# A change to a kernel

A Trainium2 kernel in raw Bass. Each change is traced through the code before it is run; then its result is given, and at the end why.

## The inputs

The reference program's inputs, by name, type and shape:

~~~text
L0_attn_a_x: float32 [4, 1024, 128]
L0_attn_a_w_qkv: float32 [384, 128]
L0_attn_a_w_fc: float32 [128, 128]
L0_attn_a_b_fc: float32 [128]
L0_attn_a_gamma: float32 [128]
L0_attn_a_beta: float32 [128]
L0_attn_b_Wq: float32 [128, 1024]
L0_attn_b_Wk: float32 [128, 512]
L0_attn_b_Wv: float32 [128, 512]
L0_attn_b_Wo: float32 [1024, 128]
L0_ffn_gate_w: float32 [128, 8]
L0_ffn_w1: float32 [8, 128, 512]
L0_ffn_w2: float32 [8, 512, 128]
~~~

## The kernel

This version passes the check below. Parts that the changes do not touch are left out, as marked.

~~~python
import concourse.bass as bass
from concourse import mybir
from contextlib import ExitStack
F32 = mybir.dt.float32
F16 = mybir.dt.float16
BF16 = mybir.dt.bfloat16
U32 = mybir.dt.uint32
ALU = mybir.AluOpType
ACT = mybir.ActivationFunctionType
AX_X = mybir.AxisListType.X
P = 128
B, S = 4, 1024
T = S // P
# ... lines 14 to 16 left out
E = 8
FC = 4
CAP = 2 * S // E
CH = CAP // P
ROWS = E * B
SCALE = float(P) ** -0.5
EPS = 1e-5
ONE = 8
WS = 64.0
class Steps:
    def __init__(self, sem):
        self.sem, self.base, self.n, self.outer = sem, ONE, 0, []
    @property
    def at(self):
        return self.base + self.n
    def step(self, instruction, n=1):
        instruction.then_inc(self.sem, n)
        self.n += n
        return self.at
    def expect(self, n=1):
        self.n += n
        return self.at
# ... lines 39 to 41 left out
    def leave(self, rounds):
        base, n, per = self.outer.pop()
        assert self.n == per, (self.sem, self.n)
        self.base, self.n = base, n + rounds * per
def flat(ap):
    return ap.rearrange("p a b -> p (a b)")
class Net:
# ... lines 49 to 51 left out
    def sb(self, ctx, name, shape, dt=F32):
        self.n += 1
        return ctx.enter_context(self.nc.sbuf_tensor(f"{name}_{self.n}", shape, dt))
    def ps(self, ctx, name, shape, dt=F32):
        self.n += 1
        return ctx.enter_context(self.nc.psum_tensor(f"{name}_{self.n}", shape, dt))
    def sem(self, ctx, name):
        self.n += 1
        return ctx.enter_context(self.nc.semaphore(f"{name}_{self.n}"))
    def makers(self, ctx):
        self.stage_sems = []
        def sem(name, swdge=False):
            if swdge:
                return self.sem(ctx, name)
            self.stage_sems.append(self.sem(ctx, name))
            return self.stage_sems[-1]
        return (lambda *a: self.sb(ctx, *a)), (lambda *a: self.ps(ctx, *a)), sem
    def raise_sems(self):
        with self.nc.Block() as block:
            @block.sync
            def _(sp):
                for s in self.stage_sems:
                    sp.sem_inc(s, ONE)
def load_stage(net, d):
# ... lines 76 to 85 left out
    with ExitStack() as tmp:
# ... lines 87 to 90 left out
        with nc.Block() as block:
            @block.sync
            def _(sp):
                for k in parts:
                    sp.dma_start(raw[k][:], d[k]).then_inc(s_raw[k], 16)
                x_tiles = d["x"].rearrange("(t p) c -> p t c", p=P)
                n = 0
                for b in range(B):
                    sp.dma_start(net.x[:, b * T:(b + 1) * T, :], x_tiles[:, b * T:(b + 1) * T, :]).then_inc(s_rest, 16)
                    n += 16
                for k in plain:
                    sp.dma_start(net.w[k][:], d[k]).then_inc(s_rest, 16)
                    n += 16
                sp.wait_ge(s_rest, n)
            @block.scalar
            def _(act):
                for k in parts:
                    act.wait_ge(s_raw[k], 16)
                    nc.scalar.activation(net.hi[k][:], raw[k][:], ACT.Copy, scale=WS).then_inc(s_hi, 1)
            @block.vector
            def _(dve):
                for i, k in enumerate(parts):
                    dve.wait_ge(s_raw[k], 16)
                    dve.wait_ge(s_hi, i + 1)
                    nc.vector.scalar_tensor_tensor(net.lo[k][:], raw[k][:], WS, net.hi[k][:], ALU.mult, ALU.subtract)
def norm_stats(nc, dve, done, sem_var, sem_std, stats, work, mean, rstd, src, n, loop):
    loop(n, lambda i, k: nc.vector.bn_stats(stats[:, bass.ds(i, 1), :].rearrange("p a b -> p (a b)"), src(i)))
    dve.wait_ge(done.sem, done.at)
# ... lines 119 to 123 left out
    dve.wait_ge(done.sem, done.at)
    done.step(nc.vector.tensor_scalar(mean, total, 0.5, None, op0=ALU.mult))
    done.step(nc.vector.tensor_tensor(sq, diff, diff, ALU.mult))
    dve.wait_ge(done.sem, done.at)
    done.step(nc.vector.tensor_scalar(sq, sq, 0.25, EPS, op0=ALU.mult, op1=ALU.add))
    dve.wait_ge(done.sem, done.at)
    sem_var.step(nc.vector.scalar_tensor_tensor(var, var, 1.0 / P, sq, ALU.mult, ALU.add))
    dve.wait_ge(sem_std.sem, sem_std.expect())
    done.step(nc.vector.reciprocal(rstd, var))
    dve.wait_ge(done.sem, done.at)
# ... lines 134 to 142 left out
def attention_a(net):
    nc, w = net.nc, net.w
    with ExitStack() as ctx:
        sb, ps, sem = net.makers(ctx)
# ... lines 147 to 161 left out
        psT = ps("psT", [P, S])
        psS = [ps(f"psS{i}", [P, S]) for i in range(2)]
        psC = ps("psC", [P, 512])
        s_var, s_std = sem("var"), sem("std")
        s_dve, s_pool = sem("dve"), sem("pool")
# ... lines 167 to 172 left out
        with nc.Block() as block:
            @block.tensor
            def _(pe):
                pe.matmul(psC[:, 0:P], w["wq_a"][:], w["wk_a"][:], start=True, stop=True).then_inc(s_g, 1)
                with pe.Fori(0, B) as b:
# ... lines 178 to 184 left out
                    pe.matmul(psC[:, P:P + 1], w["wv_aT"][:], xsum[:], start=True, stop=True).then_inc(s_v, 1)
                    pe.wait_ge(s_vb, ONE + b + 1)
                    pe.matmul(psC[:, 2 * P:3 * P], vsum_b[:], w["wfc_T"][:], start=True, stop=True).then_inc(s_c, 1)
                    pe.wait_ge(s_xhi, ONE + b + 1)
                    pe.wait_ge(s_xlo, ONE + b + 1)
                    for c in range(2):
                        cols = slice(c * 512, (c + 1) * 512)
                        for i, (l, r) in enumerate(((g_hi, xT_hi), (g_hi, xT_lo), (g_lo, xT_hi))):
                            last = pe.matmul(psT[:, cols], l[:], r[:, cols], start=(i == 0), stop=(i == 2))
# ... lines 194 to 196 left out
                    for t in range(T):
                        pe.wait_ge(s_exp, ONE + b * T + t - 1) if t >= 1 else pe.wait_ge(s_exp, ONE + b * T)
                        rows = slice(t * P, (t + 1) * P)
                        for c in range(2):
                            cols = slice(c * 512, (c + 1) * 512)
                            for i, (l, r) in enumerate(((qg_hi, xT_hi), (qg_hi, xT_lo), (qg_lo, xT_hi))):
                                last = pe.matmul(psS[t % 2][:, cols], l[:, rows], r[:, cols],
                                                 start=(i == 0), stop=(i == 2))
                        last.then_inc(s_s, 1)
            @block.vector
            def _(dve):
# ... lines 208 to 210 left out
                done.step(nc.vector.scalar_tensor_tensor(g_lo[:], psC[:, 0:P], WS, g_hi[:], ALU.mult, ALU.subtract))
                stats_of_x(net, dve, done, var, std, stats, work, mean[:], rstd[:])
                hvar, hstd = Steps(s_hvar), Steps(s_hstd)
                with dve.Fori(0, B) as b:
# ... lines 215 to 218 left out
                    for t in range(T):
                        i = b * T + t
                        nc.vector.tensor_scalar(xs[:, t, :], net.x[:, bass.ds(i, 1), :].rearrange("p a b -> p (a b)"),
                                                mean[:, bass.ds(i, 1)], rstd[:, bass.ds(i, 1)],
                                                op0=ALU.subtract, op1=ALU.mult).then_inc(s_xs, 1)
                    dve.wait_ge(s_xT, ONE + b + 1)
                    nc.vector.reduce_sum(xsum[:], psT[:], AX_X).then_inc(s_xsum, 1)
                    dve.wait_ge(s_xhi, ONE + b + 1)
                    dve.wait_ge(s_s, ONE + b * T)
                    nc.vector.tensor_tensor(xT_lo[:], psT[:], xT_hi[:], ALU.subtract).then_inc(s_xlo, 1)
                    dve.wait_ge(s_v, ONE + b + 1)
                    done.step(nc.vector.tensor_copy(vsum[:], psC[:, P:P + 1]))
                    dve.wait_ge(done.sem, done.at)
                    nc.vector.tensor_copy(vsum_b[:], vsum[:].to_broadcast([P, P])).then_inc(s_vb, 1)
                    dve.wait_ge(s_c, ONE + b + 1)
                    done.step(nc.vector.tensor_copy(crow[:], psC[:, 2 * P:3 * P]))
                    dve.wait_ge(s_qg, ONE + b + 1)
                    dve.wait_ge(s_qghi, ONE + b + 1)
                    nc.vector.tensor_tensor(qg_lo[:], psT[:], qg_hi[:], ALU.subtract).then_inc(s_qglo, 1)
                    for t in range(T):
                        dve.wait_ge(s_s, ONE + b * T + t + 1)
                        done.step(nc.vector.reduce_max(nmax[:, t:t + 1], psS[t % 2][:], AX_X, negate=True))
                        dve.wait_ge(done.sem, done.at)
                        nc.vector.tensor_scalar(nbias[:, t:t + 1], nmax[:, t:t + 1], SCALE / WS, None,
                                                op0=ALU.mult).then_inc(s_nb, 1)
                    dve.wait_ge(s_exp, ONE + (b + 1) * T)
                    done.step(nc.vector.reciprocal(rinv[:], rowsum[:]))
                    dve.wait_ge(done.sem, done.at)
                    done.step(nc.vector.tensor_tensor(wsum[:], rinv[:], rowsum[:], ALU.mult))
                    dve.wait_ge(done.sem, done.at)
                    for t in range(T):
                        done.step(nc.vector.scalar_tensor_tensor(h[:, t, :], crow[:], wsum[:, t:t + 1], xs[:, t, :],
                                                                 ALU.mult, ALU.add))
                    dve.wait_ge(done.sem, done.at)
                    done.step(nc.vector.tensor_tensor(h[:], h[:], w["bfc"][:, None, :].to_broadcast([P, T, P]), ALU.add))
                    dve.wait_ge(done.sem, done.at)
# ... lines 255 to 259 left out
                    dve.wait_ge(s_pool, ONE + 3 * b)
                    for t in range(T):
                        nc.vector.tensor_scalar(hn[:, t, :], h[:, t, :], hmean[:, t:t + 1], hrstd[:, t:t + 1],
                                                op0=ALU.subtract, op1=ALU.mult).then_inc(s_hn, 1)
                    for steps in (done, hvar, hstd):
                        steps.leave(B)
            @block.scalar
            def _(act):
                act.wait_ge(s_g, ONE + 1)
                nc.scalar.activation(g_hi[:], psC[:, 0:P], ACT.Copy, scale=WS).then_inc(s_ghi, 1)
                act.wait_ge(s_var, ONE + 1)
                nc.scalar.activation(work[:, 2, :], work[:, 2, :], ACT.Sqrt).then_inc(s_std, 1)
                with act.Fori(0, B) as b:
                    act.wait_ge(s_xsum, ONE + b + 1)
                    act.wait_ge(s_s, ONE + b * T)
                    nc.scalar.activation(xT_hi[:], psT[:], ACT.Copy).then_inc(s_xhi, 1)
                    act.wait_ge(s_qg, ONE + b + 1)
                    nc.scalar.activation(qg_hi[:], psT[:], ACT.Copy).then_inc(s_qghi, 1)
                    for t in range(T):
                        act.wait_ge(s_nb, ONE + b * T + t + 1)
                        if t >= 2:
                            act.wait_ge(s_exp, ONE + b * T + t - 1)
                        else:
                            act.wait_ge(s_exp, ONE + b * T)
                        nc.scalar.activation(prob[:, t % 2, :], psS[t % 2][:], ACT.Exp, bias=nbias[:, t:t + 1],
                                             scale=SCALE / WS, accum_out=rowsum[:, t:t + 1]).then_inc(s_exp, 1)
                    act.wait_ge(s_hvar, ONE + b + 1)
                    nc.scalar.activation(hwork[:, 2, :], hwork[:, 2, :], ACT.Sqrt).then_inc(s_hstd, 1)
            @block.gpsimd
            def _(pool):
                with pool.Fori(0, B) as b:
                    rows = net.x[:, bass.ds(b * T, T), :]
                    pool.wait_ge(s_hn, ONE + (b + 1) * T)
                    nc.gpsimd.tensor_tensor(hn[:], hn[:], w["gamma"][:, None, :].to_broadcast([P, T, P]), ALU.mult).then_inc(s_pool, 1)
                    pool.wait_ge(s_pool, ONE + b * 3 + 1)
                    nc.gpsimd.tensor_tensor(hn[:], hn[:], w["beta"][:, None, :].to_broadcast([P, T, P]), ALU.add).then_inc(s_pool, 1)
                    pool.wait_ge(s_pool, ONE + b * 3 + 2)
                    nc.gpsimd.tensor_tensor(rows, rows, hn[:], ALU.add).then_inc(s_pool, 1)
def ffn(net, xn_dram, out=None):
    with ExitStack() as ctx:
        idx = net.sb(ctx, "idx", [P, CH, ROWS], U32)
        token = net.sb(ctx, "token", [P, CH, ROWS])
        weight = net.sb(ctx, "weight", [P, CH, ROWS])
        ffn_route(net, xn_dram, idx, token, weight)
        ffn_experts(net, xn_dram, idx, token, weight, out)
def ffn_route(net, xn_dram, idx, token, weight):
    nc, w = net.nc, net.w
# ... lines 307 to 312 stand in the diff
        sb, ps, sem = net.makers(ctx)
        stats, work = sb("stats", [P, NT, 6]), sb("work", [P, 4, NT])
        mean, rstd = sb("mean", [P, NT]), sb("rstd", [P, NT])
        xs = [sb(f"xs{i}", [P, T, P]) for i in range(2)]
        xT = [sb(f"xT{i}", [P, S]) for i in range(2)]
# ... lines 318 to 340 stand in the diff
        with nc.Block() as block:
            @block.sync
            def _(sp):
                for b in range(B):
                    sp.wait_ge(s_xs, ONE + (b + 1) * T)
                    sp.dma_start(xn_tiles[:, b * T:(b + 1) * T, :], xs[b % 2][:]).then_inc(s_xn[b % 2], 16)
                for i in range(2):
                    sp.wait_ge(s_xn[i], ONE + 16 * B // 2)
            @block.tensor
            def _(pe):
                for b in range(B):
                    pe.wait_ge(s_xs, ONE + (b + 1) * T)
                    if b >= 2:
                        pe.wait_ge(s_xTs, ONE + b - 1)
                    for t in range(T):
                        last = pe.transpose(psT[b % 2][:, t * P:(t + 1) * P], xs[b % 2][:, t, :], w["ident"][:])
                    last.then_inc(s_xT, 1)
                    pe.wait_ge(s_xTs, ONE + b + 1)
                    if b:
                        pe.wait_ge(s_lgs, ONE + b)
                    for t in range(T):
                        last = pe.matmul(psL[:, t * E:(t + 1) * E], xT[b % 2][:, t * P:(t + 1) * P], w["gate"][:],
                                         start=True, stop=True)
                    last.then_inc(s_lg, 1)
                def count(mask):
                    for t in range(T):
                        last = pe.matmul(psC[:, 0:ROWS], w["ones"][:], mask[:, t, :], start=(t == 0), stop=(t == T - 1))
                    last.then_inc(s_count, 1)
                def rank(mask):
                    for t in range(T):
                        for i in range(t + 1):
# ... lines 372 to 394 stand in the diff
                nc.scalar.activation(work[:, 2, :], work[:, 2, :], ACT.Sqrt).then_inc(s_std, 1)
                for b in range(B):
                    act.wait_ge(s_xT, ONE + b + 1)
                    if b >= 2:
                        act.wait_ge(s_lg, ONE + b - 1)
                    nc.scalar.activation(xT[b % 2][:], psT[b % 2][:], ACT.Copy).then_inc(s_xTs, 1)
                act.wait_ge(s_sub, ONE + 1)
                nc.scalar.activation(prob[:], prob[:], ACT.Exp).then_inc(s_exp, 1)
            @block.vector
            def _(dve):
                done, var, std, mask, used = Steps(s_dve), Steps(s_var), Steps(s_std), Steps(s_mask), Steps(s_used)
                counts = Steps(s_count)
                def settle():
                    dve.wait_ge(done.sem, done.at)
                stats_of_x(net, dve, done, var, std, stats, work, mean[:], rstd[:])
                for b in range(B):
                    if b >= 2:
                        dve.wait_ge(s_xT, ONE + b - 1)
                        dve.wait_ge(s_xn[b % 2], ONE + 16 * (b // 2))
                    for t in range(T):
                        i = b * T + t
                        nc.vector.tensor_scalar(xs[b % 2][:, t, :], net.x[:, i, :], mean[:, i:i + 1], rstd[:, i:i + 1],
                                                op0=ALU.subtract, op1=ALU.mult).then_inc(s_xs, 1)
                for b in range(B):
                    dve.wait_ge(s_lg, ONE + b + 1)
                    nc.vector.tensor_copy(logits[:, b * T:(b + 1) * T, :].rearrange("p t e -> p (t e)"),
                                          psL[:, 0:T * E]).then_inc(s_lgs, 1)
                dve.wait_ge(s_lgs, ONE + B)
                done.step(nc.vector.reduce_max(top[:], logits[:], AX_X))
# ... lines 424 to 430 stand in the diff
                settle()
                done.step(nc.vector.reciprocal(tot[:], tot[:]))
                settle()
                for b in range(B):
                    rows = slice(b * T, (b + 1) * T)
# ... lines 436 to 472 stand in the diff
                                                         ALU.is_ge, ALU.mult))
# ... lines 474 to 488 stand in the diff
                dve.wait_ge(s_rank, ONE + 1)
                ranks = psR[:, 0:T * ROWS].rearrange("p (t r) -> p t r", t=T)
                done.step(nc.vector.tensor_tensor(slot[:], ranks, over_tiles(room), ALU.is_le))
                settle()
                done.step(nc.vector.tensor_tensor(equal[:], slot[:], equal[:], ALU.mult))
                settle()
                mask.step(nc.vector.tensor_tensor(taken[:], above[:], equal[:], ALU.add))
                dve.wait_ge(s_mask, mask.at)
                dve.wait_ge(s_rank, ONE + 2)
                done.step(nc.vector.tensor_tensor(slot[:], ranks, taken[:], ALU.mult))
# ... lines 499 to 520 stand in the diff
    LOOK = 2
    XB = 4
    UNITS = B * E
    with ExitStack() as ctx:
        sb, ps, sem = net.makers(ctx)
        xg = [sb(f"xg{i}", [P, CH, P]) for i in range(XB)]
        xg_hi, xg_lo = ([sb(f"xg_{n}{i}", [P, CAP], F16) for i in range(2)] for n in ("hi", "lo"))
        hid = [sb(f"hid{i}", [P, FC * CAP]) for i in range(2)]
        hid_hi, hid_lo = ([sb(f"hid_{n}{i}", [P, FC, CAP], F16) for i in range(2)] for n in ("hi", "lo"))
        y_hi, y_lo = ([sb(f"y_{n}{i}", [P, CH, P], F16) for i in range(2)] for n in ("hi", "lo"))
        place = [sb(f"place{i}", [P, CH, S], F16) for i in range(2)]
        rounded = sb("rounded", [P, S], BF16)
        psX = ps("psX", [P, 512])
        psH = [ps(f"psH{i}", [P, FC * CAP]) for i in range(2)]
        psY = ps("psY", [P, 512])
        psA = ps("psA", [P, S])
# ... lines 537 to 543 left out
        with nc.Block() as block:
            @block.gpsimd
            def _(pool):
                for n in range(UNITS + LOOK):
                    if n >= XB:
                        pool.wait_ge(s_xT, ONE + n - XB + 1)
                    r = n % UNITS
                    for c in range(CH):
                        pool.indirect_dma_start(xg[n % XB][:, c, :], None, xn_dram,
                                                bass.IndirectOffsetOnAxis(ap=idx[:, c, r:r + 1], axis=0)
                                                ).then_inc(s_xg[n % XB], 16)
            @block.tensor
            def _(pe):
                def turn(b, u):
                    pe.wait_ge(s_xg[u % XB], 16 * CH * (b * (E // XB) + u // XB + 1))
                    pe.wait_ge(s_xlo, ONE + b * E + u)
                    for c in range(CH):
                        last = pe.transpose(psX[:, c * P:(c + 1) * P], xg[u % XB][:, c, :], w["ident"][:])
                    last.then_inc(s_xT, 1)
                def up(b, u):
                    pe.wait_ge(s_xlo, ONE + b * E + u + 1)
                    pe.wait_ge(s_gelu, ONE + b * E + u - 1)
                    for f in range(FC):
                        col = (u % E * FC + f) * P
                        for i, (l, r) in enumerate(((net.hi, xg_hi), (net.hi, xg_lo), (net.lo, xg_hi))):
                            last = pe.matmul(psH[u % 2][:, f * CAP:(f + 1) * CAP], l["w1"][:, col:col + P], r[u % 2][:],
                                             start=(i == 0), stop=(i == 2))
                    last.then_inc(s_h, 1)
                def down(b, u):
                    pe.wait_ge(s_hlo, ONE + b * E + u + 1)
                    pe.wait_ge(s_ylo, ONE + b * E + u)
                    for c in range(CH):
# ... lines 576 to 582 left out
                def back(b, u):
# ... lines 584 to 587 left out
                    for t in range(T):
                        for c in range(CH):
                            for i, r in enumerate((y_hi, y_lo)):
                                last = pe.matmul(psA[:, t * P:(t + 1) * P], place[u % 2][:, c, t * P:(t + 1) * P],
                                                 r[u % 2][:, c, :], start=(u == 0 and t % 4 == 0 and c == 0 and i == 0),
                                                 stop=(u == E - 1 and c == CH - 1 and i == 1), skip_group_check=True)
                    last.then_inc(s_back, 1)
                for u in range(LOOK):
                    turn(0, u)
                    up(0, u)
                with pe.Fori(0, B) as b:
                    for u in range(E):
                        turn(b, u + LOOK)
                        down(b, u)
                        up(b, u + LOOK)
                        back(b, u)
            @block.scalar
            def _(act):
                def cast(b, u):
                    act.wait_ge(s_xT, ONE + b * E + u + 1)
                    act.wait_ge(s_h, ONE + b * E + u - 1)
                    nc.scalar.activation(xg_hi[u % 2][:], psX[:, 0:CAP], ACT.Copy).then_inc(s_xhi, 1)
                def gelu(b, u):
                    act.wait_ge(s_h, ONE + b * E + u + 1)
                    act.wait_ge(s_hlo, ONE + b * E + u - 1)
                    nc.scalar.activation(hid[u % 2][:], psH[u % 2][:], ACT.Gelu_apprx_tanh,
                                         scale=1.0 / WS).then_inc(s_gelu, 1)
                def weigh(b, u):
                    act.wait_ge(s_y, ONE + b * E + u + 1)
                    act.wait_ge(s_back, ONE + b * E + u - 1)
                    for c in range(CH):
                        nc.scalar.activation(y_hi[u % 2][:, c, :], psY[:, c * P:(c + 1) * P], ACT.Copy,
                                             scale=weight[:, c, bass.ds(b * E + u, 1)]).then_inc(s_yhi, 1)
                for u in range(LOOK):
                    cast(0, u)
                    gelu(0, u)
                with act.Fori(0, B) as b:
                    for u in range(E):
                        cast(b, u + LOOK)
                        weigh(b, u)
                        gelu(b, u + LOOK)
            @block.vector
            def _(dve):
                def low(b, u):
                    dve.wait_ge(s_xhi, ONE + b * E + u + 1)
                    nc.vector.tensor_tensor(xg_lo[u % 2][:], psX[:, 0:CAP], xg_hi[u % 2][:], ALU.subtract).then_inc(s_xlo, 1)
                def split(b, u):
# ... lines 635 to 638 left out
                    nc.vector.tensor_tensor(hid_lo[u % 2][:].rearrange("p f s -> p (f s)"), hid[u % 2][:],
                                            hid_hi[u % 2][:].rearrange("p f s -> p (f s)"), ALU.subtract).then_inc(s_hlo, 1)
# ... lines 641 to 643 left out
                        last = nc.vector.tensor_scalar(place[u % 2][:, c, :], w["iota"][:], token[:, c, bass.ds(b * E + u, 1)],
                                                       None, op0=ALU.is_equal)
                    last.then_inc(s_place, 1)
                def weigh_low(b, u):
                    dve.wait_ge(s_yhi, ONE + CH * (b * E + u + 1))
# ... lines 649 to 656 left out
                with dve.Fori(0, B) as b:
# ... lines 658 to 665 left out
                    rows = net.x[:, bass.ds(b * T, T), :]
                    nc.vector.tensor_tensor(rows, rows, rounded[:].rearrange("p (t c) -> p t c", t=T),
                                            ALU.add).then_inc(s_added, 1)
            @block.sync
            def _(sp):
                if out is not None:
                    out_tiles = out.rearrange("(t p) c -> p t c", p=P)
                    for b in range(B):
                        sp.wait_ge(s_added, ONE + b + 1)
                        sp.dma_start(out_tiles[:, b * T:(b + 1) * T, :], net.x[:, b * T:(b + 1) * T, :]).then_inc(s_out, 16)
                    sp.wait_ge(s_out, ONE + 16 * B)
def attention_b(net):
# ... lines 678 to 691 left out
    with ExitStack() as ctx:
        sb, ps, sem = net.makers(ctx)
# ... lines 694 to 706 left out
        psT = ps("psT", [P, S])
# ... lines 708 to 721 left out
        def until(eng, s, b, per, n):
            if isinstance(b, int) and b * per + n <= 0:
                return
            eng.wait_ge(s, ONE + b * per + n)
        def pe_scores(pe, b, a, z):
            g, q, j = unit(a, z)
            r, width, k = j % 2, (q + 1) * P, slot_of(a)
            bank, rows = score_bank(k, z), slice(q * P, (q + 1) * P)
# ... lines 730 to 740 left out
        def pe_proj(pe, b, k, n):
# ... lines 742 to 745 left out
            if i < GROUP + 1:
                key, col = ("wk", j * P) if i == 0 else ("wq", (j * GROUP + i - 1) * P)
                for c in range(2):
                    cols = bass.ds(seq * S + c * 512, 512)
# ... lines 750 to 774 left out
        def pe_turn(pe, b, a, z):
            g, q, j = unit(a, z)
            until(pe, s_p[z], b, NP, a + 1)
            for c in range(0, q + 1, 4):
                n = CHUNKS * a + (2 if z else c // 4)
                until(pe, s_Ts, b, CHUNKS * NP, n - 1)
                for i in range(c, min(q + 1, c + 4)):
                    at = n % 2 * 512 + (i - c) * P
# ... lines 783 to 797 left out
        def dve_xT_low(dve, b):
            dve.wait_ge(s_xhi, ONE + b + 1)
            nc.vector.tensor_tensor(xT_lo[:, b * S:(b + 1) * S], psT[:], xT_hi[:, b * S:(b + 1) * S],
                                    ALU.subtract).then_inc(s_xlo, 1)
        def dve_rope(dve, b, k, n):
# ... lines 803 to 807 left out
            nc.vector.tensor_tensor(by_cos[m % 2][:], src[:], w["cos"][:], ALU.mult).then_inc(s_rope, 1)
            for lo, hi in ((0, HALF), (HALF, 0)):
                nc.vector.tensor_tensor(by_sin[m % 2][lo:lo + HALF, :], src[hi:hi + HALF, :], w["sin"][hi:hi + HALF, :],
                                        ALU.mult).then_inc(s_rope, 1)
        def dve_max(dve, b, a, z, done):
# ... lines 813 to 816 left out
            dve.wait_ge(done.sem, done.at)
            nc.vector.tensor_scalar(nbias[:, z, a % NP:a % NP + 1], nmax[:, z, a % NP:a % NP + 1], SCALE / (WS * WS), None,
                                    op0=ALU.mult).then_inc(s_nb[z], 1)
        def dve_divide(dve, b, a, z, done):
# ... lines 821 to 823 left out
            dve.wait_ge(done.sem, done.at)
            p = prob[z][a % 2][:, 0:(q + 1) * P]
            nc.vector.tensor_scalar(p, p, rinv[:, z, a % NP:a % NP + 1], 1.0 / WS, op0=ALU.mult, op1=ALU.mult).then_inc(s_p[z], 1)
# ... lines 827 to 866 left out
        with nc.Block() as block:
            @block.tensor
            def _(pe):
# ... lines 870 to 901 left out
            def _(dve):
# ... lines 903 to 907 left out
                for b in range(B):
                    if b >= 2:
                        dve.wait_ge(s_xT, ONE + b - 1)
                    for t in range(T):
                        i = b * T + t
                        nc.vector.tensor_scalar(xs_of(b)[:, t * P:(t + 1) * P], net.x[:, i, :], mean[:, i:i + 1],
                                                rstd[:, i:i + 1], op0=ALU.subtract, op1=ALU.mult).then_inc(s_xs, 1)
# ... lines 915 to 921 left out
                with dve.Fori(0, B) as b:
# ... lines 923 to 933 left out
                    for c in range(2):
                        until(dve, s_y, b, 2, c + 1)
                        rows = net.x[:, bass.ds(b * T + c * 4, 4), :]
                        nc.vector.tensor_tensor(rows, psT[:, c * 512:(c + 1) * 512].rearrange("p (t c) -> p t c", t=4), rows,
                                                ALU.add).then_inc(s_ys, 1)
            @block.gpsimd
            def _(pool):
                R = GROUP + 1
                def rotate(n, i, r):
                    m = (r * R + i) % 2
                    cos, sin, hi, lo = by_cos[m], by_sin[m], qk_hi[r][i], qk_lo[r][i]
                    if i == 0 and not isinstance(n, int):
                        pool.wait_ge(s_s[0], ONE + n * PAIRS - PAIRS)
                        pool.wait_ge(s_s[1], ONE + n * PAIRS - PAIRS)
                    pool.wait_ge(s_rope, ONE + 3 * (n * R + i + 1))
                    nc.gpsimd.tensor_tensor(hi[:], cos[:], sin[:], ALU.add).then_inc(s_rsum, 1)
                    nc.gpsimd.tensor_tensor(cos[:], cos[:], sin[:], ALU.add).then_inc(s_rsum, 1)
                    pool.wait_ge(s_rsum, ONE + 2 * (n * R + i + 1))
                    nc.gpsimd.tensor_tensor(lo[:], cos[:], hi[:], ALU.subtract).then_inc(s_rot, 1)
                for i in range(R):
                    rotate(0, i, 0)
                with pool.Fori(0, B * NKV // 2) as h:
                    for r in range(2):
                        for i in range(R):
                            rotate(2 * h + r + 1, i, 1 - r)
            @block.scalar
            def _(act):
                act.wait_ge(s_var, ONE + 1)
                nc.scalar.activation(work[:, 2, :], work[:, 2, :], ACT.Sqrt).then_inc(s_std, 1)
                for b in range(B):
                    act.wait_ge(s_xT, ONE + b + 1)
                    nc.scalar.activation(xT_hi[:, b * S:(b + 1) * S], psT[:], ACT.Copy).then_inc(s_xhi, 1)
                for k in range(-PROJ, LOOK):
                    act_take(act, 0, k)
                act_exp(act, 0, 0, 1)
                with act.Fori(0, B) as b:
                    for k in range(STEPS):
                        kind, a = SLOTS[k]
                        if kind == "pair":
                            act_probT(act, b, a, 0)
                            act_exp(act, b, a + 1, 1)
                            act_probT(act, b, a, 1)
                        act_take(act, b, k + LOOK)
                        if kind == "pair":
                            act_oT(act, b, a)
# ... lines 979 to 1028 left out
~~~

## The check

Each version is built for the chip and then run in the instruction-level simulator with its race detector on. The run must end, and the outputs must be finite and agree with the reference within bounds. A version can fail by a data race, a semaphore race, a deadlock, NaN or inf, wrong values, a read of memory that it has not written, or a refusal by the build. The simulator fills memory that was never written with NaN and refuses most reads of bytes that still belong to an earlier tile.

## Change 1, to the kernel above

~~~diff
--- before.py
+++ after.py
@@ -307,6 +307,12 @@
     PARTS = 3
     UP = 2.0 ** 15
     COLS = 1 + PARTS
+    FINE = 32
+    COARSE = CAP // FINE
+    QUARTERS = P // FINE
+    GROUPS = ROWS // QUARTERS
+    BITS = 11
+    ROUND = 1.5 * 2.0 ** 23
     LEAST = 2.0 ** -126
     MANTISSA = 23
     with ExitStack() as ctx:
@@ -318,23 +324,35 @@
         logits, prob = sb("logits", [P, NT, E]), sb("prob", [P, NT, E])
         pairs = sb("pairs", [P, T, ROWS])
         top, tot = sb("top", [P, NT]), sb("tot", [P, NT])
-        reach, trial, step, passed = (sb(n, [P, ROWS]) for n in ("reach", "trial", "step", "passed"))
+        trial, higher, lower, step, passed = (sb(n, [P, ROWS]) for n in ("trial", "higher", "lower", "step", "passed"))
         above, equal, taken = (sb(n, [P, T, ROWS], F16) for n in ("above", "equal", "taken"))
         room, slot, part = sb("room", [P, ROWS]), sb("slot", [P, T, ROWS]), sb("part", [P, T, ROWS])
-        cols = sb("cols", [P, T, ROWS, COLS], F16)
-        to_slot = [sb(f"to_slot{i}", [P, T, CAP], F16) for i in range(2)]
+        whole = sb("whole", [P, T, ROWS])
+        cols = sb("cols", [P, B, T * E, COLS], F16)
+        coarse, fine = sb("coarse", [P, B, T * E], F16), sb("fine", [P, B, T * E], F16)
+        is_coarse, is_fine = sb("is_coarse", [P, B, T * E, COARSE], F16), sb("is_fine", [P, B, T * E, FINE], F16)
+        moved = sb("moved", [P, B, T * E, COLS, COARSE], F16)
+        summed = sb("summed", [P, GROUPS, QUARTERS, COARSE])
         psT = [ps(f"psT{i}", [P, S]) for i in range(2)]
         psL = ps("psL", [P, 512])
         psC = ps("psC", [P, 512])
         psR = ps("psR", [P, 512])
-        psI = ps("psI", [P, 512])
+        lists = psT[0][:].rearrange("p (g q k c) -> p g q k c", g=GROUPS, q=QUARTERS, k=COLS)
         s_var, s_std, s_dve = sem("var"), sem("std"), sem("dve")
         s_xs, s_xT, s_xTs, s_lg, s_lgs = sem("xs"), sem("xT"), sem("xT_sb"), sem("logits"), sem("logits_sb")
         s_xn = [sem(f"xn_dram{i}") for i in range(2)]
         s_sub, s_exp, s_mask, s_count, s_used = sem("sub"), sem("exp"), sem("mask"), sem("count"), sem("count_used")
-        s_rank, s_slots, s_listed = sem("rank"), sem("to_slot"), sem("listed")
+        s_rank, s_fine, s_moved, s_listed = sem("rank"), sem("is_fine"), sem("moved"), sem("listed")
+        s_coarse, s_cols, s_pairs, s_pool = sem("is_coarse"), sem("cols"), sem("pairs"), sem("pool")
         xn_tiles = xn_dram.rearrange("(t p) c -> p t c", p=P)
         COUNTS = 7 + MANTISSA + 2
+        def by_sequence(te):
+            return te.rearrange("p b (t e) -> p t b e", t=T)
+        def rows_of(tr):
+            return tr.rearrange("p t (b e) -> p t b e", b=B)
+        def move(engine, b, k):
+            return engine.tensor_tensor(moved[:, b, :, k, :], is_coarse[:, b],
+                                        cols[:, b, :, k][:, :, None].to_broadcast([P, T * E, COARSE]), ALU.mult)
         def over_tiles(rows):
             return rows[:][:, None, :].to_broadcast([P, T, ROWS])
         net.raise_sems()
@@ -372,23 +390,44 @@
                             last = pe.matmul(psR[:, t * ROWS:(t + 1) * ROWS], w["upto" if i == t else "ones"][:],
                                              mask[:, i, :], start=(i == 0), stop=(i == t))
                     last.then_inc(s_rank, 1)
-                with pe.Fori(0, COUNTS) as n:
-                    pe.wait_ge(s_mask, ONE + n + 1)
-                    count(above)
+                with pe.Fori(0, COUNTS // 4) as n:
+                    for i in range(4):
+                        pe.wait_ge(s_mask, ONE + 4 * n + i + 1)
+                        count(above)
                 pe.wait_ge(s_mask, ONE + COUNTS + 1)
                 rank(equal)
                 pe.wait_ge(s_mask, ONE + COUNTS + 2)
                 rank(taken)
-                with pe.Fori(0, ROWS // 2) as h:
-                    for i in range(2):
-                        pe.wait_ge(s_slots, ONE + (2 * h + i + 1) * T)
-                        for c in range(CH):
-                            for t in range(T):
-                                last = pe.matmul(psI[:, bass.ds(((2 * h + i) * CH + c) * COLS, COLS)],
-                                                 to_slot[i][:, t, c * P:(c + 1) * P],
-                                                 cols[:, t, bass.ds(2 * h + i, 1), :].rearrange("p a k -> p (a k)"),
-                                                 start=(t == 0), stop=(t == T - 1))
-                        last.then_inc(s_listed, 1)
+                with pe.Fori(0, B) as b:
+                    pe.wait_ge(s_fine, ONE + b + 1)
+                    pe.wait_ge(s_moved, ONE + COLS * (b + 1))
+                    for g in range(E // QUARTERS):
+                        for t in range(T):
+                            rows = slice(t * E + g * QUARTERS, t * E + (g + 1) * QUARTERS)
+                            group = bass.ds(b * (E // QUARTERS) + g, 1)
+                            last = pe.matmul(lists[:, group].rearrange("p a q k c -> p (a q k c)"),
+                                             is_fine[:, bass.ds(b, 1), rows, :].rearrange("p a r f -> p (a r f)"),
+                                             moved[:, bass.ds(b, 1), rows].rearrange("p a r k c -> p (a r k c)"),
+                                             start=(t == 0), stop=(t == T - 1))
+                    last.then_inc(s_listed, 1)
+            @block.gpsimd
+            def _(pool):
+                pool.wait_ge(s_pairs, ONE + 1)
+                nc.gpsimd.tensor_copy(by_sequence(cols[:, :, :, 0]), w["number"][:][:, :, None, None].to_broadcast([P, T, B, E])
+                                      ).then_inc(s_cols, 1)
+                nc.gpsimd.tensor_scalar(part[:], pairs[:], UP, None, op0=ALU.mult).then_inc(s_pool, 1)
+                for k in range(PARTS):
+                    pool.wait_ge(s_pool, ONE + 1 + k)
+                    nc.gpsimd.tensor_copy(by_sequence(cols[:, :, :, 1 + k]), rows_of(part[:])).then_inc(s_cols, 1)
+                    if k < PARTS - 1:
+                        pool.wait_ge(s_cols, ONE + 2 + k)
+                        nc.gpsimd.tensor_tensor(rows_of(part[:]), rows_of(part[:]), by_sequence(cols[:, :, :, 1 + k]),
+                                                ALU.subtract).then_inc(s_pool, 1)
+                pool.wait_ge(s_cols, ONE + COLS)
+                for b in range(B):
+                    pool.wait_ge(s_coarse, ONE + b + 1)
+                    for k in range(1, COLS):
+                        move(nc.gpsimd, b, k).then_inc(s_moved, 1)
             @block.scalar
             def _(act):
                 act.wait_ge(s_var, ONE + 1)
@@ -424,7 +463,6 @@
                 settle()
                 nc.vector.tensor_tensor(prob[:], logits[:], top[:][:, :, None].to_broadcast([P, NT, E]),
                                         ALU.subtract).then_inc(s_sub, 1)
-                done.step(nc.vector.memset(reach[:], LEAST))
                 done.step(nc.vector.memset(trial[:], LEAST * 2.0 ** 64))
                 dve.wait_ge(s_exp, ONE + 1)
                 done.step(nc.vector.reduce_sum(tot[:], prob[:], AX_X))
@@ -436,37 +474,44 @@
                     done.step(nc.vector.tensor_tensor(pairs[:, :, b * E:(b + 1) * E], prob[:, rows, :],
                                                       tot[:, rows][:, :, None].to_broadcast([P, T, E]), ALU.mult))
                 settle()
-                def probe():
+                dve.sem_inc(s_pairs, 1)
+                def probe(up):
                     mask.step(nc.vector.tensor_tensor(above[:], pairs[:], over_tiles(trial), ALU.is_ge))
+                    up()
+                    settle()
                     dve.wait_ge(s_count, counts.expect())
-                    done.step(nc.vector.scalar_tensor_tensor(passed[:], psC[:, 0:ROWS], float(CAP), trial[:],
+                    done.step(nc.vector.scalar_tensor_tensor(passed[:], psC[:, 0:ROWS], float(CAP), higher[:],
                                                              ALU.is_ge, ALU.mult))
                     settle()
-                    done.step(nc.vector.tensor_tensor(reach[:], reach[:], passed[:], ALU.max))
+                    done.step(nc.vector.tensor_tensor(trial[:], lower[:], passed[:], ALU.max))
                     settle()
                 for k in reversed(range(7)):
-                    probe()
-                    if k:
-                        done.step(nc.vector.tensor_scalar(trial[:], reach[:], 2.0 ** 2 ** (k - 1), None, op0=ALU.mult))
-                        settle()
-                done.step(nc.vector.tensor_scalar(step[:], reach[:], 0.5, None, op0=ALU.mult))
-                done.step(nc.vector.tensor_scalar(trial[:], reach[:], 1.5, None, op0=ALU.mult))
-                settle()
-                with dve.Fori(0, MANTISSA) as n:
-                    for c, per in ((done, 4), (mask, 1), (counts, 1)):
+                    def exponent():
+                        up, down = (2.0 ** 2 ** (k - 1), 2.0 ** -2 ** (k - 1)) if k else (1.0, 0.5)
+                        done.step(nc.vector.tensor_scalar(higher[:], trial[:], up, None, op0=ALU.mult))
+                        done.step(nc.vector.tensor_scalar(lower[:], trial[:], down, None, op0=ALU.mult))
+                    probe(exponent)
+                def mantissa():
+                    done.step(nc.vector.tensor_scalar(step[:], step[:], 0.5, None, op0=ALU.mult))
+                    settle()
+                    done.step(nc.vector.tensor_tensor(higher[:], trial[:], step[:], ALU.add))
+                    done.step(nc.vector.tensor_tensor(lower[:], trial[:], step[:], ALU.subtract))
+                def last_bit():
+                    done.step(nc.vector.tensor_copy(higher[:], trial[:]))
+                    done.step(nc.vector.tensor_tensor(lower[:], trial[:], step[:], ALU.subtract))
+                done.step(nc.vector.tensor_scalar(step[:], trial[:], 0.5, None, op0=ALU.mult))
+                done.step(nc.vector.tensor_scalar(trial[:], trial[:], 1.5, None, op0=ALU.mult))
+                settle()
+                rounds = (MANTISSA - 1) // BITS
+                with dve.Fori(0, rounds) as n:
+                    for c, per in ((done, 5 * BITS), (mask, BITS), (counts, BITS)):
                         c.enter(n, per)
-                    mask.step(nc.vector.tensor_tensor(above[:], pairs[:], over_tiles(trial), ALU.is_ge))
-                    done.step(nc.vector.tensor_scalar(step[:], step[:], 0.5, None, op0=ALU.mult))
-                    dve.wait_ge(s_count, counts.expect())
-                    done.step(nc.vector.scalar_tensor_tensor(passed[:], psC[:, 0:ROWS], float(CAP), trial[:],
-                                                             ALU.is_ge, ALU.mult))
-                    settle()
-                    done.step(nc.vector.tensor_tensor(reach[:], reach[:], passed[:], ALU.max))
-                    settle()
-                    done.step(nc.vector.tensor_tensor(trial[:], reach[:], step[:], ALU.add))
-                    settle()
+                    for i in range(BITS):
+                        probe(mantissa)
                     for c in (done, mask, counts):
-                        c.leave(MANTISSA)
+                        c.leave(rounds)
+                probe(last_bit)
+                reach = trial
                 mask.step(nc.vector.tensor_tensor(above[:], pairs[:], over_tiles(reach), ALU.is_ge))
                 dve.wait_ge(s_count, counts.expect())
                 done.step(nc.vector.scalar_tensor_tensor(reach[:], psC[:, 0:ROWS], float(CAP), reach[:],
@@ -474,15 +519,6 @@
                 settle()
                 mask.step(nc.vector.tensor_tensor(above[:], pairs[:], over_tiles(reach), ALU.is_gt))
                 mask.step(nc.vector.tensor_tensor(equal[:], pairs[:], over_tiles(reach), ALU.is_equal))
-                done.step(nc.vector.tensor_copy(cols[:, :, :, 0], w["number"][:][:, :, None].to_broadcast([P, T, ROWS])))
-                done.step(nc.vector.tensor_scalar(part[:], pairs[:], UP, None, op0=ALU.mult))
-                settle()
-                for k in range(PARTS):
-                    done.step(nc.vector.tensor_copy(cols[:, :, :, 1 + k], part[:]))
-                    settle()
-                    if k < PARTS - 1:
-                        done.step(nc.vector.tensor_tensor(part[:], part[:], cols[:, :, :, 1 + k], ALU.subtract))
-                        settle()
                 dve.wait_ge(s_count, counts.expect())
                 done.step(nc.vector.tensor_scalar(room[:], psC[:, 0:ROWS], -1.0, float(CAP), op0=ALU.mult, op1=ALU.add))
                 settle()
@@ -499,22 +535,45 @@
                 settle()
                 done.step(nc.vector.tensor_scalar(slot[:], slot[:], -1.0, None, op0=ALU.add))
                 settle()
-                with dve.Fori(0, ROWS // 2) as h:
-                    for i in range(2):
-                        dve.wait_ge(s_listed, ONE + 2 * h + i - 1)
-                        for t in range(T):
-                            nc.vector.tensor_scalar(to_slot[i][:, t, :], w["iota"][:, 0:CAP], slot[:, t, bass.ds(2 * h + i, 1)],
-                                                    None, op0=ALU.is_equal).then_inc(s_slots, 1)
-                dve.wait_ge(s_listed, ONE + ROWS)
-                lists = psI[:, 0:ROWS * CH * COLS].rearrange("p (r c k) -> p c r k", r=ROWS, c=CH)
-                done.step(nc.vector.tensor_copy(token[:], lists[:, :, :, 0]))
-                done.step(nc.vector.tensor_copy(weight[:], lists[:, :, :, PARTS]))
+                done.step(nc.vector.tensor_scalar(whole[:], slot[:], 1.0 / FINE, -0.5 + 0.5 / FINE, op0=ALU.mult, op1=ALU.add))
+                settle()
+                done.step(nc.vector.tensor_scalar(whole[:], whole[:], ROUND, None, op0=ALU.add))
+                settle()
+                done.step(nc.vector.tensor_scalar(whole[:], whole[:], -ROUND, None, op0=ALU.add))
+                settle()
+                done.step(nc.vector.tensor_copy(by_sequence(coarse[:]), rows_of(whole[:])))
+                done.step(nc.vector.scalar_tensor_tensor(by_sequence(fine[:]), rows_of(whole[:]), -float(FINE), rows_of(slot[:]),
+                                                         ALU.mult, ALU.add))
+                settle()
+                def where(part, n):
+                    return (w["iota"][:, 0:n][:, None, :].to_broadcast([P, T * E, n]),
+                            part[:, :, None].to_broadcast([P, T * E, n]), ALU.is_equal)
+                dve.wait_ge(s_cols, ONE + 1)
+                nc.vector.tensor_tensor(is_coarse[:, 0], *where(coarse[:, 0], COARSE)).then_inc(s_coarse, 1)
+                for b in range(B):
+                    nc.vector.tensor_tensor(is_fine[:, b], *where(fine[:, b], FINE)).then_inc(s_fine, 1)
+                    if b + 1 < B:
+                        nc.vector.tensor_tensor(is_coarse[:, b + 1], *where(coarse[:, b + 1], COARSE)).then_inc(s_coarse, 1)
+                    dve.wait_ge(s_coarse, ONE + b + 1)
+                    move(nc.vector, b, 0).then_inc(s_moved, 1)
+                dve.wait_ge(s_listed, ONE + B)
+                done.step(nc.vector.tensor_copy(summed[:], lists[:, :, :, PARTS, :]))
+                for k in reversed(range(1, PARTS)):
+                    settle()
+                    done.step(nc.vector.tensor_tensor(summed[:], summed[:], lists[:, :, :, k, :], ALU.add))
+                settle()
+                for i in range(QUARTERS):
+                    own = slice(i * FINE, (i + 1) * FINE)
+                    for q in range(QUARTERS):
+                        part_of = slice(q * FINE, (q + 1) * FINE)
+                        for c in range(CH):
+                            rows = slice(i, ROWS, QUARTERS)
+                            at = c * QUARTERS + q
+                            done.step(nc.vector.tensor_copy(token[part_of, c, rows], lists[own, :, i, 0, at]))
+                            done.step(nc.vector.tensor_scalar(weight[part_of, c, rows], summed[own, :, i, at],
+                                                              1.0 / (UP * WS), None, op0=ALU.mult))
                 settle()
                 done.step(nc.vector.tensor_tensor(flat(idx[:]), flat(token[:]), w["rowbase"][:], ALU.add))
-                for k in reversed(range(1, PARTS)):
-                    done.step(nc.vector.tensor_tensor(weight[:], weight[:], lists[:, :, :, k], ALU.add))
-                    settle()
-                done.step(nc.vector.tensor_scalar(weight[:], weight[:], 1.0 / (UP * WS), None, op0=ALU.mult))
                 settle()
 def ffn_experts(net, xn_dram, idx, token, weight, out):
     nc, w = net.nc, net.w
~~~

### Trace

1. The hunks in order.
- Constants: FINE 32, COARSE 256/32 = 8, QUARTERS 4, GROUPS 8, BITS 11.
- Buffers: `to_slot`, `psI` and `s_slots` go. `higher/lower`, `whole`, `coarse`, `fine`, `is_coarse`, `is_fine`, `moved`, `summed` come, `cols` is reshaped, `lists` is a view of `psT[0]`, and `s_fine, s_moved, s_coarse, s_cols, s_pairs, s_pool` are new.
- Tensor queue: the counting loop is unrolled by four; the list matmuls run per sequence into `psT[0]`.
- New gpsimd queue: it builds `cols` and three of the four slices of `moved`.
- Vector: `reach` memset removed; the search is rewritten around `probe(up)`; the `cols` building leaves; the list stage is replaced.

2. Shapes and PSUM. `lists` needs 8·4·4·8 = 1024 columns, exactly `psT[0]`. One group takes 4·4·8 = 128 columns, so groups 0 to 3 fill one bank and 4 to 7 the next. The stationary operand has 4·32 = 128 columns and the moving one 128. Each group runs t = 0..7 to its end before the next `start`. A later `start` clears the bank's bits but not its data, as the Trainium skill's PSUM page states, so finished groups survive. Is `psT[0]` still being read? Its last user is the scalar copy into `xT[0]` for b = 2, and the tensor queue passes `pe.wait_ge(s_xTs, ONE + b + 1)` before it gets there. Closed. With `psI` gone, the printed PSUM tiles take 2·2+3 = 7 banks.

3. SBUF growth: `is_fine` 4·64·32·2 = 16384 bytes and `moved` 4·64·4·8·2 = 16384, plus `is_coarse` 4096, against 8192 removed with `to_slot`. The total cannot be formed with the weight allocations left out.

4. Search counts. Masks: 7 exponent probes, 2·11 mantissa probes, 1 `last_bit` make 30; the check of `reach` is 31 and `is_gt` 32. COUNTS is 7+23+2 = 32, and 32//4 = 8 trips of four agree. `equal` is 33 and `taken` 34, meeting `COUNTS + 1` and `COUNTS + 2`. Per mantissa probe `done` gains step, higher, lower, passed, trial = 5, matching `5 * BITS`.

5. Search ordering. `higher` and `lower` are rewritten while the count runs, but the previous probe ended in `settle()`, so their readers are done. `passed` reads `higher` after `settle()`. `trial` is rewritten only after the count wait, which follows the mask's completion. At the hand-over, `step` is made from `trial` and then `trial` is overwritten by 1.5·`trial`, and `settle()` precedes the next use. `psC` is read by `passed`, and the next mask is issued after `settle()`, so the next count cannot overwrite it early. Likely closed.

6. Search values. The start is 2^-62; moves of 32, 16, 8, 4, 2, 1 exponents reach 2^-125 to 2^1, and k = 0 keeps or halves. The mantissa begins at 1.5 with step 0.5; after 22 halvings the step is 2^-23 relative, and `last_bit` keeps or subtracts it. On a pass `max(lower, higher)` gives higher, otherwise lower. The result is the largest passing value. Closed.

7. The gpsimd part chain. `dve.sem_inc(s_pairs, 1)` follows `settle()`, so `pairs` has landed. `s_pool` goes 1 for the scaling and 2 and 3 for the subtractions; waits `ONE + 1 + k` need 1, 2, 3. `s_cols` goes 1 for column 0, then 2, 3, 4; waits need 2, 3 and `ONE + COLS`. Everything is SBUF, legal for GpSimd. The vector queue's `dve.wait_ge(s_cols, ONE + 1)` covers column 0, its only read of `cols`. Closed.

8. Slot split. For slot 0, `whole` is round(-0.484) = 0; slot 31 gives round(0.484) = 0; slot 32 gives round(0.516) = 1; slot -1 gives -1, which matches no coarse index. `fine` is slot - 32·whole. Each step is settled. Closed.

9. Who signals `moved`? The tensor queue waits `pe.wait_ge(s_moved, ONE + COLS * (b + 1))`. Increments come from two engines: gpsimd, `for k in range(1, COLS): move(nc.gpsimd, b, k).then_inc(s_moved, 1)`, three per sequence; and vector, `move(nc.vector, b, 0).then_inc(s_moved, 1)`, one per sequence. For b = 0 the threshold is ONE + 4, meant to be gpsimd's three plus vector's one.

Can gpsimd supply the fourth? Its b = 1 moves wait only for `s_coarse >= ONE + 2`. The vector queue issues `is_coarse[:, 0]`, `is_fine[:, 0]`, `is_coarse[:, 1]`, and only then the wait and `move(nc.vector, 0, 0)`. So `s_coarse` reaches ONE + 2 before that move has completed. Gpsimd, finished with k = 1, 2, 3 of b = 0, may then do k = 1 of b = 1 and raise `s_moved` to ONE + 4 with the vector move still pending.

10. Does another wait exclude this? `pe.wait_ge(s_fine, ONE + b + 1)` is raised by `is_fine[:, 0]`, also issued before the move. `pool.wait_ge(s_coarse, ONE + b + 1)` is raised by the same earlier vector instructions. Nothing on gpsimd ahead of its b = 2 moves waits for a vector move, and nothing there waits for the tensor queue's use of b = 0. The engines are unsynchronized except through semaphores, as the Trainium skill's architecture page states. So the wait at ONE + 4 can be met by {three of b = 0, vector} or by {three of b = 0, first of b = 1}. In the second case the matmul reads `moved[:, 0, :, 0, :]`, the token column, unwritten.

11. Other trips. At b = 1 the threshold is ONE + 8; six gpsimd increments plus one vector increment are 7, and gpsimd's first of b = 2, allowed once `is_coarse[:, 2]` is done, makes 8 without vector's move of b = 1. The same holds at b = 2. Only b = 3, needing all 16, is unambiguous. Likely timing favours the vector move, since gpsimd must finish three b = 0 moves first, but likelihood is not an order.

12. List reading. `s_listed` rises once per sequence and vector waits `ONE + B`, so all groups are complete. Column k = 0 carries the token, 1 to 3 the weight parts. Row is group·4+i, matching `slice(i, ROWS, QUARTERS)`; coarse index c·4+q and partition q·32+fine rebuild slot = coarse·32+fine. Partition starts are 0, 32, 64, 96, and the tensor additions into `summed` take one PSUM input each. `token` and `weight` are settled before `idx`. Closed.

13. Weighing. The search, the splitting and the addressing hold. The fault is `s_moved`, counted by two engines with nothing holding gpsimd to the current sequence. Any unordered read of `moved` follows from that ambiguous wait, and with the likely timing of step 11 the semaphore race comes before a data race. Wrong values or NaN would need an unlikely timing. The forecast is a semaphore race on `s_moved`, met at the tensor queue's b = 0 wait.

Verdict before the run: it fails with a semaphore race (chance of passing: 9 in 100).

### Result

The version was refused by the build.

~~~text
AssertionError: scalar_tensor_tensor: out lowers to [[256, 128], [8, 8], [64, 4], [1, 8]], which has 3 free dimensions of more than one element; the compiler back end takes at most two besides the partition dimension (contiguous dimensions merge: slice or rearrange the operand so that they do, or issue one scalar_tensor_tensor per outer index) (the compiler back end: "ScalarTensorTensor instruction requires 2D or 3D inputs")
  line 1044, in build: ffn(net, xn_dram)
  line 303, in ffn: ffn_route(net, xn_dram, idx, token, weight)
  line 442, in ffn_route: @block.vector
  line 545, in _: done.step(nc.vector.scalar_tensor_tensor(by_sequence(fine[:]), rows_of(whole[:]), -float(FINE), rows_of(slot[:]),
~~~

## Trying a fix

The message names `out` of the `fine` scalar_tensor_tensor: a 256-element partition row, then tile [8, 8], sequence [64, 4], expert [1, 8]. The change stores `fine` by sequence and views it with `by_sequence`; 8 experts span 8 elements but sequences step 64, so only tile and expert could merge, and sequence stands between. The limit is two free dimensions. One instruction per sequence leaves tiles and experts, while keeping the layout that the matmuls need. It is the only printed scalar_tensor_tensor with such operands. Step 9's separate fault, hidden by this refusal, is mended too: `s_moved` mixes 3 gpsimd and 1 vector increments per sequence. Reordering would not cure it, since vector can also run ahead of gpsimd; here each engine gets its own count, so vector gets `s_number`.

~~~diff
--- before.py
+++ after.py
@@ -345,4 +345,5 @@
         s_rank, s_fine, s_moved, s_listed = sem("rank"), sem("is_fine"), sem("moved"), sem("listed")
         s_coarse, s_cols, s_pairs, s_pool = sem("is_coarse"), sem("cols"), sem("pairs"), sem("pool")
+        s_number = sem("number_moved")
         xn_tiles = xn_dram.rearrange("(t p) c -> p t c", p=P)
         COUNTS = 7 + MANTISSA + 2
@@ -401,5 +402,6 @@
                 with pe.Fori(0, B) as b:
                     pe.wait_ge(s_fine, ONE + b + 1)
-                    pe.wait_ge(s_moved, ONE + COLS * (b + 1))
+                    pe.wait_ge(s_moved, ONE + PARTS * (b + 1))
+                    pe.wait_ge(s_number, ONE + b + 1)
                     for g in range(E // QUARTERS):
                         for t in range(T):
@@ -543,6 +545,8 @@
                 settle()
                 done.step(nc.vector.tensor_copy(by_sequence(coarse[:]), rows_of(whole[:])))
-                done.step(nc.vector.scalar_tensor_tensor(by_sequence(fine[:]), rows_of(whole[:]), -float(FINE), rows_of(slot[:]),
-                                                         ALU.mult, ALU.add))
+                for b in range(B):
+                    done.step(nc.vector.scalar_tensor_tensor(by_sequence(fine[:])[:, :, b, :], rows_of(whole[:])[:, :, b, :],
+                                                             -float(FINE), rows_of(slot[:])[:, :, b, :],
+                                                             ALU.mult, ALU.add))
                 settle()
                 def where(part, n):
@@ -556,5 +560,5 @@
                         nc.vector.tensor_tensor(is_coarse[:, b + 1], *where(coarse[:, b + 1], COARSE)).then_inc(s_coarse, 1)
                     dve.wait_ge(s_coarse, ONE + b + 1)
-                    move(nc.vector, b, 0).then_inc(s_moved, 1)
+                    move(nc.vector, b, 0).then_inc(s_number, 1)
                 dve.wait_ge(s_listed, ONE + B)
                 done.step(nc.vector.tensor_copy(summed[:], lists[:, :, :, PARTS, :]))
~~~

Each new operand has at most two free dimensions, and the four `done` increments are counted before `settle()`. `s_moved` now gains PARTS = 3 per sequence from gpsimd alone and `s_number` gains 1 from vector alone, so every later increment follows those that the tensor waits count. One semaphore is added. Refusals in later lines and races on interleaved columns remain possible, because the build stopped before simulation; the printed counts and addresses agree, which favours a pass. Chance of passing: 77 in 100.

The patched version passed the check.

The run confirms that the build accepts one `scalar_tensor_tensor` per sequence and that the whole version passes; it was not run on a chip. The patch cures the refusal and keeps the change's layout and overlap, at the price of four instructions for one. The split of `s_moved` rests on the code: no run tested the shared count, so no run shows that hunk to be necessary. No other printed place needs mending.

## Why change 1 failed

For `scalar_tensor_tensor` the build takes at most two free dimensions besides the partition, counted after contiguous ones have merged; the rule comes from the message. Before the change nothing of this kind was at risk: there was no slot split, and the search gave this instruction whole `[P, ROWS]` rows, with one free dimension each. For the count that step 9 found shared, the rule is that an uncounted increment must be ordered after the wait or after the counted ones.

On a chip. The build refuses this version, so no program exists and nothing reaches a chip.

The trace in hindsight. Step 8 went wrong. Its rounding arithmetic holds, but it closed with "Each step is settled" without lowering the operands of the `scalar_tensor_tensor` that makes `fine`. The strides could be computed from the printed `te.rearrange("p b (t e) -> p t b e", t=T)` and the `[P, B, T * E]` tile; the limit itself came with the message.

Steps 9 to 11 describe a real ambiguity by the code, and the patched version no longer has it. The failing version was never simulated, so no run showed the race. A refusal by the build comes before any race, so the forecast of step 13 fell with step 8.

To carry over. When a change feeds a rearranged view to an instruction, write out its strides, merge what is contiguous and count the free dimensions left; `scalar_tensor_tensor` takes at most two besides the partition. Do this before tracing semaphores, since a refusal precedes every race.
